# A change to a kernel

A Trainium2 kernel in Tile for eight cores. Each change is traced through the code before it is run; then its result is given, and at the end why.

## The reference

~~~python
import numpy as np
import jax
import jax.numpy as jnp
def _softmax(x, axis=-1):
    return jax.nn.softmax(x, axis=axis)
def _gelu(x):
    return jax.nn.gelu(x, approximate=True)
def _silu(x):
    return jax.nn.silu(x)
def _sigmoid(x):
    return jax.nn.sigmoid(x)
def _layernorm(x, axis=-1, eps=1e-05):
    m = jnp.mean(x, axis=axis, keepdims=True)
    v = jnp.var(x, axis=axis, keepdims=True)
    return (x - m) / jnp.sqrt(v + eps)
def _scatter_add(tgt, idx, src, axis=0):
    return tgt.at[idx].add(src)
def _segment_sum(src, seg, n):
    return jax.ops.segment_sum(src, seg, n)
kernel_name = 'mk_seq_postln_d1_jaxref_r8_3b742f'
def setup_float32(seed: int=0):
    np.random.seed(seed)
    _w = jnp.asarray
    def _L0_attn_setup():
        import jax, jax.numpy as jnp
        import numpy as np
        D_MODEL = 128
        N_HEADS = 16
        D_HEAD = D_MODEL // N_HEADS
        GN_EPS = 1e-05
        key = jax.random.key(0)
        ks = jax.random.split(key, 5)
        B, T = (2, 256)
        s = 1.0 / np.sqrt(D_MODEL)
        x = jax.random.normal(ks[0], (B, T, D_MODEL), dtype=jnp.float32)
        W_q = jax.random.normal(ks[1], (D_MODEL, D_MODEL), dtype=jnp.float32) * s
        W_k = jax.random.normal(ks[2], (D_MODEL, D_MODEL), dtype=jnp.float32) * s
        W_v = jax.random.normal(ks[3], (D_MODEL, D_MODEL), dtype=jnp.float32) * s
        W_o = jax.random.normal(ks[4], (D_MODEL, D_MODEL), dtype=jnp.float32) * s
        gn_weight = jnp.ones((D_MODEL,), dtype=jnp.float32)
        gn_bias = jnp.zeros((D_MODEL,), dtype=jnp.float32)
        return {'x': x, 'W_q': W_q, 'W_k': W_k, 'W_v': W_v, 'W_o': W_o, 'gn_weight': gn_weight, 'gn_bias': gn_bias}
    _L0_attn_in = _L0_attn_setup()
    def _L0_ffn_setup():
        import jax, jax.numpy as jnp
        import numpy as np
        TOP_K = 2
        NUM_EXPERTS = 8
        DIM = 128
        HIDDEN = 352
        BS, SLEN = (2, 128)
        def _grouped_ffn(x, w1, w2, w3, counts):
            num_experts = w1.shape[0]
            ends = jnp.cumsum(counts)
            starts = ends - counts
            t = jnp.arange(x.shape[0])
            out = jnp.zeros((x.shape[0], w2.shape[-1]), x.dtype)
            for e in range(num_experts):
                m = ((t >= starts[e]) & (t < ends[e])).astype(x.dtype)[:, None]
                xe = x * m
                h = jax.nn.silu(xe @ w1[e]) * (xe @ w3[e])
                out = out + h @ w2[e] * m
            return out
        key = jax.random.key(0)
        k = jax.random.split(key, 5)
        std = 0.02
        return {'x': jax.random.normal(k[0], (BS, SLEN, DIM), jnp.float32), 'gate_w': jax.random.normal(k[1], (NUM_EXPERTS, DIM), jnp.float32) * std, 'expert_bias': jnp.zeros((NUM_EXPERTS,), jnp.float32), 'w1': jax.random.normal(k[2], (NUM_EXPERTS, DIM, HIDDEN), jnp.float32) * std, 'w2': jax.random.normal(k[3], (NUM_EXPERTS, HIDDEN, DIM), jnp.float32) * std, 'w3': jax.random.normal(k[4], (NUM_EXPERTS, DIM, HIDDEN), jnp.float32) * std}
    _L0_ffn_in = _L0_ffn_setup()
    _d = {'L0_attn_x': _L0_attn_in['x'], 'L0_attn_W_q': _L0_attn_in['W_q'], 'L0_attn_W_k': _L0_attn_in['W_k'], 'L0_attn_W_v': _L0_attn_in['W_v'], 'L0_attn_W_o': _L0_attn_in['W_o'], 'L0_attn_gn_weight': _L0_attn_in['gn_weight'], 'L0_attn_gn_bias': _L0_attn_in['gn_bias'], 'L0_ffn_gate_w': _L0_ffn_in['gate_w'], 'L0_ffn_expert_bias': _L0_ffn_in['expert_bias'], 'L0_ffn_w1': _L0_ffn_in['w1'], 'L0_ffn_w2': _L0_ffn_in['w2'], 'L0_ffn_w3': _L0_ffn_in['w3']}
    _x0 = _d['L0_attn_x']
    _d['L0_attn_x'] = jax.random.normal(jax.random.fold_in(jax.random.key(0), 1), (2, 1024, 128), dtype=_x0.dtype)
    del _x0
    return _d
def reference_float32(L0_attn_x, L0_attn_W_q, L0_attn_W_k, L0_attn_W_v, L0_attn_W_o, L0_attn_gn_weight, L0_attn_gn_bias, L0_ffn_gate_w, L0_ffn_expert_bias, L0_ffn_w1, L0_ffn_w2, L0_ffn_w3):
    def _L0_attn_ref(x, W_q, W_k, W_v, W_o, gn_weight, gn_bias):
        import jax, jax.numpy as jnp
        import numpy as np
        D_MODEL = 128
        N_HEADS = 16
        D_HEAD = D_MODEL // N_HEADS
        GN_EPS = 1e-05
        B, T, _ = x.shape
        H, Dh = (N_HEADS, D_HEAD)
        q = (x @ W_q.T).reshape(B, T, H, Dh)
        k = (x @ W_k.T).reshape(B, T, H, Dh)
        v = (x @ W_v.T).reshape(B, T, H, Dh)
        gammas = jnp.asarray([1.0 - 2.0 ** (-5.0 - i) for i in range(H)], dtype=jnp.float32)
        idx = jnp.arange(T, dtype=jnp.float32)
        diff = idx[:, None] - idx[None, :]
        decay = jnp.where(diff >= 0, gammas[:, None, None] ** jnp.maximum(diff, 0.0), 0.0)
        scale = jnp.sqrt(jnp.asarray(Dh, dtype=x.dtype))
        qk = jnp.einsum('bthd,bshd->bhts', q, k)
        attn = qk * decay[None] / scale
        y = jnp.einsum('bhts,bshd->bthd', attn, v)
        yg = y.transpose(0, 2, 3, 1)
        mean = yg.mean(axis=(2, 3), keepdims=True)
        var = yg.var(axis=(2, 3), keepdims=True)
        yn = (yg - mean) / jnp.sqrt(var + GN_EPS)
        yn = yn * gn_weight.reshape(1, H, Dh, 1) + gn_bias.reshape(1, H, Dh, 1)
        y = yn.transpose(0, 3, 1, 2).reshape(B, T, H * Dh)
        return y @ W_o.T
    def _L0_ffn_ref(x, gate_w, expert_bias, w1, w2, w3):
        import jax, jax.numpy as jnp
        import numpy as np
        TOP_K = 2
        NUM_EXPERTS = 8
        DIM = 128
        HIDDEN = 352
        BS, SLEN = (2, 128)
        def _grouped_ffn(x, w1, w2, w3, counts):
            num_experts = w1.shape[0]
            ends = jnp.cumsum(counts)
            starts = ends - counts
            t = jnp.arange(x.shape[0])
            out = jnp.zeros((x.shape[0], w2.shape[-1]), x.dtype)
            for e in range(num_experts):
                m = ((t >= starts[e]) & (t < ends[e])).astype(x.dtype)[:, None]
                xe = x * m
                h = jax.nn.silu(xe @ w1[e]) * (xe @ w3[e])
                out = out + h @ w2[e] * m
            return out
        bs, slen, dim = x.shape
        num_experts = gate_w.shape[0]
        xf = x.reshape(bs * slen, dim)
        scores = jax.nn.softmax((xf @ gate_w.T).astype(jnp.float32), axis=-1)
        _, sel = jax.lax.top_k(scores + expert_bias, TOP_K)
        top_scores = jnp.take_along_axis(scores, sel, axis=1).reshape(-1)
        sel_flat = sel.reshape(-1)
        counts = jnp.zeros((num_experts,), jnp.int32).at[sel_flat].add(1)
        order = jnp.argsort(sel_flat, stable=True)
        top_scores_sorted = top_scores[order]
        token_idx = order // TOP_K
        routed = xf[token_idx] * top_scores_sorted[:, None].astype(xf.dtype)
        routed_out = _grouped_ffn(routed, w1, w2, w3, counts)
        out = jnp.zeros_like(xf).at[token_idx].add(routed_out)
        return out.reshape(bs, slen, dim)
    x = L0_attn_x
    x = _layernorm(x + _L0_attn_ref(x, L0_attn_W_q, L0_attn_W_k, L0_attn_W_v, L0_attn_W_o, L0_attn_gn_weight, L0_attn_gn_bias), axis=-1)
    x = _layernorm(x + _L0_ffn_ref(x, L0_ffn_gate_w, L0_ffn_expert_bias, L0_ffn_w1, L0_ffn_w2, L0_ffn_w3), axis=-1)
    return x
_drawn_inputs = setup_float32
def setup_float32(seed=0):
    import zlib
    import numpy as np
    out = dict(_drawn_inputs(seed))
    spreads = {'L0_attn_gn_weight': (1.0, 0.2),
     'L0_attn_gn_bias': (0.0, 0.1),
     'L0_ffn_expert_bias': (0.0, 0.8)}
    factors = {'L0_ffn_gate_w': 8.0, 'L0_ffn_w1': 8.0, 'L0_ffn_w2': 8.0, 'L0_ffn_w3': 8.0}
    for name, (base, spread) in spreads.items():
        noise = np.random.default_rng([zlib.crc32(name.encode()), seed]).standard_normal(out[name].shape)
        drawn = base * np.exp(spread * noise) if base else spread * noise
        out[name] = jnp.asarray(drawn.astype(out[name].dtype))
    for name, factor in factors.items():
        out[name] = (out[name] * factor).astype(out[name].dtype)
    return out
def setup_inputs():
    return {k: jnp.asarray(v).astype(jnp.bfloat16) for k, v in setup_float32(0).items()}
def reference(**inputs):
    out = reference_float32(**{k: v.astype(jnp.float32) for k, v in inputs.items()})
    return jax.tree.map(lambda v: v.astype(jnp.bfloat16), out)
~~~

## The kernel

This version passes the check below.

~~~python
import numpy as np
import ml_dtypes
import concourse.bass as bass
from concourse import mybir
BF = mybir.dt.bfloat16
F32 = mybir.dt.float32
ALU = mybir.AluOpType
ACTF = mybir.ActivationFunctionType
AX = mybir.AxisListType
H, DH, D, E, HID = 16, 8, 128, 8, 352
G8 = [list(range(8))]
def input_shard_spec():
    return {"L0_attn_x": ("core_a", ("core_b", "hbm"), None)}
def _pack(parts):
    cols, off, pos = [], {}, 0
    for name, a in parts:
        b = np.ascontiguousarray(a).view(np.uint16).reshape(128, -1)
        off[name] = (pos, b.shape[1], a.dtype == np.float32)
        pos += b.shape[1]
        cols.append(b)
    return np.ascontiguousarray(np.concatenate(cols, axis=1)).view(np.float32), off
def _consts():
    bf, f4 = ml_dtypes.bfloat16, np.float32
    gam = np.array([1.0 - 2.0 ** (-5.0 - i) for i in range(H)], dtype=np.float64)
    lg = np.log(gam)
    ch = np.arange(D)
    hh = ch // DH
    bm = (hh[:, None] == hh[None, :]).astype(np.float64)
    cm = np.eye(D) - 1.0 / D
    t = np.arange(256)
    dq = np.exp(lg[hh][:, None] * t[None, :])
    qm = ((ch[:, None] % 32) // 8 == np.arange(4)[None, :]).astype(np.float64)
    s = np.arange(128)
    dk = np.exp(-lg[None, None, :] * (s[:, None, None] + 128.0 * np.arange(2)[None, :, None]))
    wt = np.zeros((D, 8, 8))
    for p in range(8):
        for r in range(8):
            if r // 4 == p // 4 and r < p:
                wt[:, p, r] = np.exp(lg[hh] * 256.0 * (p - r))
    ss = np.arange(128) % 64
    cau = (np.arange(64)[None, :] >= ss[:, None]).astype(np.float64)
    t1 = _pack([("dk", dk.reshape(128, 32).astype(f4)), ("qm", qm.astype(f4)), ("dq", dq.astype(bf)), ("bm", bm.astype(bf))])
    t2 = _pack([("wt", wt.reshape(128, 64).astype(f4)), ("gm", (bm / 8192.0).astype(f4)), ("cau", cau.astype(bf)), ("cm", cm.astype(bf))])
    return t1, t2
def bc(ap, axis, n):
    a = ap.unsqueeze(axis)
    sh = list(a.shape)
    sh[axis] = n
    return a.to_broadcast(sh)
def kernel(tc, ins, outs):
    nc = tc.nc
    V, S, P, T, SP = nc.vector, nc.scalar, nc.gpsimd, nc.tensor, nc.sync
    ET = mybir.EngineType
    out = outs[0]
    (t1_np, o1), (t2_np, o2) = _consts()
    t1_d = nc.inline_tensor(t1_np, name="t1_tab")
    t2_d = nc.inline_tensor(t2_np, name="t2_tab")
    pidv = V.partition_id()
    x = ins["L0_attn_x"].rearrange("b t c -> (b t) c")
    with tc.sbuf_pool(name="sb", bufs=1) as sb, tc.psum_pool(name="ps", bufs=1) as ps:
        def st(shape, dt, name):
            return sb.tile(shape, dt, name=name)
        def bank(tag, name, shape=(128, 512), dt=F32):
            return ps.tile(list(shape), dt, name=name, tag=tag)
        ug = st([128, 8, 8], F32, "ug")
        stall = st([128, 8, 4], F32, "stall")
        ev = [st([128, 8, 128], BF, f"ev{i}") for i in range(2)]
        with tc.collective(replica_groups=G8, shared_outs=[ug[:], stall[:], ev[0][:], ev[1][:]], sems=4) as cc, \
                tc.manual_schedule(engines={ET.PE, ET.Activation, ET.DVE, ET.SP}):
            sems = cc.sems
            S.preload_act_table_set("natural_log_exp_and_others")
            xs0 = st([128, 2, 128], BF, "xs0")
            SP.dma_start(out=xs0[:], in_=x.rearrange("(i p) c -> p i c", p=128))
            wr = {k: st([128, 128], BF, "w" + k) for k in "qkvo"}
            t1 = st([128, t1_np.shape[1]], F32, "t1")
            t2 = st([128, t2_np.shape[1]], F32, "t2")
            def tab(tile, off, name):
                p, n, f = off[name]
                a = tile[:, p // 2:(p + n) // 2]
                return a if f else a.bitcast(BF)
            SP.dma_start(out=wr["k"][:], in_=ins["L0_attn_W_k"][:, :])
            SP.dma_start(out=wr["v"][:], in_=ins["L0_attn_W_v"][:, :])
            SP.dma_start(out=t1[:], in_=t1_d[:, :])
            SP.dma_start(out=wr["q"][:], in_=ins["L0_attn_W_q"][:, :])
            SP.dma_start(out=t2[:], in_=t2_d[:, :])
            SP.dma_start(out=wr["o"][:], in_=ins["L0_attn_W_o"][:, :])
            w1 = st([128, 8, HID], BF, "w1")
            w3 = st([128, 8, HID], BF, "w3")
            w2a = st([128, 8, 256], BF, "w2a")
            w2b = st([96, 8, 128], BF, "w2b")
            w1s, w3s, w2 = ins["L0_ffn_w1"].rearrange("e c h -> c e h"), ins["L0_ffn_w3"].rearrange("e c h -> c e h"), ins["L0_ffn_w2"]
            gw = st([8, 128], BF, "gw")
            gn = st([128, 2], BF, "gn")
            eb = st([128, 8], BF, "eb")
            SP.dma_start(out=gw[:], in_=ins["L0_ffn_gate_w"][:, :])
            SP.dma_start(out=gn[:, 0:1], in_=ins["L0_attn_gn_weight"][:].unsqueeze(1))
            SP.dma_start(out=gn[:, 1:2], in_=ins["L0_attn_gn_bias"][:].unsqueeze(1))
            SP.dma_start(out=eb[:], in_=ins["L0_ffn_expert_bias"][:].partition_broadcast(128))
            dk = tab(t1, o1, "dk").rearrange("p (c h) -> p c h", c=2)
            qm, dq, bm = (tab(t1, o1, n) for n in ("qm", "dq", "bm"))
            wtall, gmat, cau, cmat = (tab(t2, o2, n) for n in ("wt", "gm", "cau", "cm"))
            idt = st([128, 128], BF, "idt")
            ident = idt[:]
            P.memset(ident, 1.0)
            P.affine_select(out=ident, in_=ident, compare_op=ALU.is_equal, fill=0.0, base=0, pattern=[[-1, 128]], channel_multiplier=1)
            v4 = st([128, 2, 4, 4, 32], BF, "v4")
            V.memset(v4[:], 0.0)
            epsv = st([128, 2], F32, "epsv")
            V.memset(epsv[:, 0:1], 1e-5 * 1024)
            V.memset(epsv[:, 1:2], 0.0)
            epst = st([128, 1], F32, "epst")
            V.memset(epst[:], 1e-5)
            mh = st([128, 1], F32, "mh")
            V.memset(mh[:], -0.5)
            on = st([128, 128], BF, "on")
            V.memset(on[:], 1.0)
            tpx = bank("b0", "tpx", (128, 2, 128), BF)
            for i in range(2):
                T.transpose(tpx[:, i, :], xs0[:, i, :], ident)
            xT = st([128, 256], BF, "xT")
            V.tensor_copy(xT[:], tpx[:].rearrange("p i c -> p (i c)"))
            wT = st([128, 3, 128], BF, "wT")
            tpw = {}
            for j, k in enumerate("kvq"):
                tpw[k] = bank(f"b{[1, 2, 7][j]}", "tp" + k, (128, 128), BF)
                T.transpose(tpw[k][:], wr[k][:], ident)
                if k != "q":
                    S.activation(wT[:, j, :], tpw[k][:], ACTF.Copy)
            kv = [bank(f"b{3 + i}", f"kv{i}", (128, 256)) for i in range(2)]
            for i in range(2):
                T.matmul(kv[i][:], xT[:, 128 * i:128 * i + 128], wT[:, 0:2, :].rearrange("p a c -> p (a c)"), start=True, stop=True)
            kd = st([128, 2, 128], BF, "kd")
            vb = st([128, 2, 128], BF, "vb")
            for i in range(2):
                V.tensor_tensor(kd[:, i, :].rearrange("p (h d) -> p h d", h=H), kv[i][:, 0:128].rearrange("p (h d) -> p h d", h=H), bc(dk[:, i, :], 2, DH), ALU.mult)
                S.activation(vb[:, i, :], kv[i][:, 128:256], ACTF.Copy, scale=float(8.0 ** -0.5))
            S.activation(wT[:, 2, :], tpw["q"][:], ACTF.Copy)
            for j in range(4):
                P.tensor_copy(v4[:, :, :, j, 8 * j:8 * j + 8], vb[:].rearrange("p c (g r) -> p c g r", g=4)[:, :, :, 8 * j:8 * j + 8])
            up3 = bank("b7", "up3", (128, 128))
            T.matmul(up3[:], kd[:, 0, :], vb[:, 0, :], start=True, stop=False)
            T.matmul(up3[:], kd[:, 1, :], vb[:, 1, :], start=False, stop=True)
            qp = bank("b5", "qp", (128, 256))
            T.matmul(qp[:], wT[:, 2, :], xT[:], start=True, stop=True)
            tk = bank("b6", "tk", (128, 2, 128), BF)
            for i in range(2):
                T.transpose(tk[:, i, :], kd[:, i, :], ident)
            up = bank("b0", "up", (128, 3, 128))
            T.matmul(up[:, 1, :], kd[:, 0, :], vb[:, 0, :], start=True, stop=True)
            T.matmul(up[:, 2, :], kd[:, 0, :], vb[:, 0, :], start=True, stop=False)
            T.matmul(up[:, 2, :], kd[0:64, 1, :], vb[0:64, 1, :], start=False, stop=True)
            T.matmul(up[:, 0, :], kd[0:64, 0, :], vb[0:64, 0, :], start=True, stop=True)
            um = st([128, 128], F32, "um")
            V.tensor_tensor(um[:], up3[:], bm, ALU.mult)
            uc = st([128, 8], F32, "uc")
            V.tensor_reduce(uc[:], um[:].rearrange("p (h d) -> p d h", h=H), AX.X, ALU.add)
            n0 = cc.remote_dma_broadcast_einops(ug[:], uc[:], remote_sem=sems[0], repeat="R p f -> S p R f")
            qd = st([128, 256], BF, "qd")
            V.tensor_tensor(qd[:], qp[:], dq, ALU.mult)
            kT = st([128, 256], BF, "kT")
            S.activation(kT[:], tk[:].rearrange("p i c -> p (i c)"), ACTF.Copy)
            qe = st([128, 4, 256], BF, "qe")
            for j in (0, 1, 2):
                V.tensor_scalar(qe[:, j, :], qd[:], qm[:, j:j + 1], None, op0=ALU.mult)
            S.activation(qe[:, 3, :], qd[:], ACTF.Copy, scale=qm[:, 3:4])
            S.dma_start(out=w1[:, 0:4, :], in_=w1s[:, 0:4, :])
            S.dma_start(out=w3[:, 0:4, :], in_=w3s[:, 0:4, :])
            pg = [bank(f"b{1 + g}", f"pg{g}", (128, 2, 4, 64)) for g in range(4)]
            pb = [st([128, 2, 4, 64], BF, f"pb{g}") for g in range(4)]
            pr = [st([128, 2, 4, 64], BF, f"pr{g}") for g in range(2)]
            for c in range(2):
                for g in range(4):
                    for hf in range(2):
                        o = 128 * c + 64 * hf
                        T.matmul(pg[g][64 * hf:64 * hf + 64, c], kT[32 * g:32 * g + 32, o:o + 64], qe[32 * g:32 * g + 32, :, o:o + 64],
                                 start=True, stop=True, tile_position=(32 * g, 64 * hf))
            cs = st([128, 3, 128], BF, "cs")
            V.tensor_tensor(cs[:], up[:], bc(bm, 1, 3), ALU.mult)
            def pmask(g, src):
                V.tensor_tensor(pb[g][:].rearrange("p c j t -> p (c j) t"), src, bc(cau, 1, 8), ALU.mult)
            for g in (2, 3):
                S.activation(pr[g - 2][:], pg[g][:], ACTF.Copy)
            pmask(0, pg[0][:].rearrange("p c j t -> p (c j) t"))
            pmask(2, pr[0][:].rearrange("p c j t -> p (c j) t"))
            pmask(1, pg[1][:].rearrange("p c j t -> p (c j) t"))
            pmask(3, pr[1][:].rearrange("p c j t -> p (c j) t"))
            y = [bank(f"b{5 + hf}", f"y{hf}", (128, 2, 64)) for hf in range(2)]
            qdv = qd[:].rearrange("p (c f t) -> p c f t", c=2, f=2)
            def ymm(gs):
                for c in range(2):
                    for j in range(4):
                        for g in gs:
                            for hf in range(2):
                                T.matmul(y[hf][32 * g:32 * g + 32, c, :], v4[64 * hf:64 * hf + 64, c, g, j, :], pb[g][64 * hf:64 * hf + 64, c, j, :],
                                         start=(c == 0 and j == 0), stop=False, skip_group_check=True, tile_position=(64 * hf, 32 * g))
            ymm((0, 2))
            ymm((1, 3))
            T.matmul(y[1][:, 0, :], cs[:, 0, :], qdv[:, 0, 1, :], start=False, stop=False, skip_group_check=True)
            T.matmul(y[0][:, 1, :], cs[:, 1, :], qdv[:, 1, 0, :], start=False, stop=False, skip_group_check=True)
            T.matmul(y[1][:, 1, :], cs[:, 2, :], qdv[:, 1, 1, :], start=False, stop=False, skip_group_check=True)
            cc.wait_inc(sems[0], n0, acquire=[ug[:]])
            sw = st([128, 8, 8], F32, "sw")
            V.tensor_tensor(sw[:], ug[:], bc(wtall[:, bass.ds(pidv * 8, 8)], 2, 8), ALU.mult)
            s0 = st([128, 8], F32, "s0")
            V.tensor_reduce(s0[:], sw[:].rearrange("p r d -> p d r"), AX.X, ALU.add)
            sbk = st([128, 16, 8], BF, "sbk")
            V.tensor_tensor(sbk[:], bm.rearrange("p (h d) -> p h d", h=H), bc(s0[:], 1, H), ALU.mult)
            for hf in range(2):
                T.matmul(y[hf][:], sbk[:].rearrange("p h d -> p (h d)"), qdv[:, :, hf, :], start=False, stop=True, skip_group_check=True)
            sg = st([128, 4], F32, "sg")
            ysb = st([128, 2, 2, 64], BF, "ysb")
            jk = st([128, 2, 64], BF, "jk")
            for hf in range(2):
                S.activation(jk[:], y[hf][:], ACTF.Square, accum_out=sg[:, hf:hf + 1])
            for hf in (1, 0):
                V.tensor_scalar(ysb[:, :, hf, :], y[hf][:], 1.0, None, op0=ALU.mult, op1=ALU.add, accum_out=sg[:, 2 + hf:3 + hf])
            n1 = cc.remote_dma_broadcast_einops(stall[:], sg[:], remote_sem=sems[1], repeat="R p f -> S p R f")
            rx = st([128, 144], BF, "rx")
            P.tensor_copy(rx[:, 0:128], cmat)
            gT = st([128, 8], BF, "gT")
            gtp = bank("b0", "gtp", (128, 8), BF)
            T.transpose(gtp[:], gw[:], ident[0:8, 0:8])
            S.activation(gT[:], gtp[:], ACTF.Copy)
            cgp = bank("b7", "cgp", (128, 8))
            T.matmul(cgp[:], cmat, gT[:], start=True, stop=True)
            S.activation(rx[:, 128:136], cgp[:], ACTF.Copy)
            V.tensor_tensor(rx[:, 136:144], cgp[:], rx[:, 128:136], ALU.subtract)
            wo = bank("b0", "wo", (128, 136))
            T.matmul(wo[:, 128:136], wr["o"][:], rx[:, 136:144], start=True, stop=False, skip_group_check=True)
            T.matmul(wo[:], wr["o"][:], rx[:, 0:136], start=False, stop=True, skip_group_check=True)
            woc = st([128, 144], BF, "woc")
            wog = st([128, 144], BF, "wog")
            S.activation(woc[:, 0:136], wo[:], ACTF.Copy)
            V.tensor_tensor(woc[:, 136:144], wo[:, 128:136], woc[:, 128:136], ALU.subtract)
            V.tensor_scalar(wog[:, 0:136], wo[:], gn[:, 0:1], None, op0=ALU.mult)
            V.scalar_tensor_tensor(wog[:, 136:144], wo[:, 128:136], gn[:, 0:1], wog[:, 128:136], op0=ALU.mult, op1=ALU.subtract)
            gnb = st([128, 128], BF, "gnb")
            V.tensor_scalar(gnb[:], on[:], gn[:, 1:2], None, op0=ALU.mult)
            R = [bank(f"b{1 + i}", f"R{i}", (128, 136)) for i in range(2)]
            def racc(i, lhs, rhs, first=False, last=False):
                T.matmul(R[i][:, 128:136], lhs, rhs[:, 136:144], start=first, stop=False, skip_group_check=True)
                T.matmul(R[i][:], lhs, rhs[:, 0:136], start=False, stop=last, skip_group_check=True)
            for i in range(2):
                racc(i, xT[:, 128 * i:128 * i + 128], rx, first=True)
                racc(i, gnb[:], woc)
            mv = bank("b3", "mv", (128, 2))
            T.matmul(mv[:], gmat, epsv[:], start=True, stop=False)
            S.dma_start(out=w1[:, 4:8, :], in_=w1s[:, 4:8, :])
            S.dma_start(out=w3[:, 4:8, :], in_=w3s[:, 4:8, :])
            S.dma_start(out=w2a[:], in_=w2[:, 0:256, :].rearrange("e (p k) d -> p e (k d)", k=2))
            S.dma_start(out=w2b[:], in_=w2[:, 256:352, :].rearrange("e p d -> p e d"))
            cc.wait_inc(sems[1], n1, acquire=[stall[:]])
            red = st([128, 2], F32, "red")
            V.tensor_reduce(red[:], stall[:, bass.ds((pidv // 4) * 4, 4), :].rearrange("p r (f a) -> p f r a", f=2), AX.XY, ALU.add)
            T.matmul(mv[:], gmat, red[:], start=False, stop=True)
            nv = st([128, 1], F32, "nv")
            V.tensor_scalar(nv[:], mv[:, 1:2], mv[:, 1:2], mv[:, 0:1], op0=ALU.mult, op1=ALU.subtract)
            lv = st([128, 1], F32, "lv")
            rs_ = st([128, 1], F32, "rs_")
            S.activation(lv[:], nv[:], ACTF.Ln, scale=-1.0)
            S.activation(rs_[:], lv[:], ACTF.Exp, scale=-0.5)
            yn = st([128, 256], BF, "yn")
            V.tensor_scalar(yn[:], ysb[:].rearrange("p c f t -> p (c f t)"), mv[:, 1:2], rs_[:], op0=ALU.subtract, op1=ALU.mult)
            for i in range(2):
                racc(i, yn[:, 128 * i:128 * i + 128], wog, last=True)
            warm = bank("b7", "warm", (128, 512))
            def heat(n):
                for _ in range(n):
                    T.matmul(warm[:, 0:128], idt[:], on[:], start=True, stop=True, skip_group_check=True)
            heat(12)
            ssq = st([128, 2], F32, "ssq")
            jk2 = st([128, 128], BF, "jk2")
            rsb = st([128, 2, 128], BF, "rsb")
            mx = st([128, 2], F32, "mx")
            le = st([128, 2, 8], F32, "le")
            ex = st([128, 2, 8], F32, "ex")
            den = st([128, 2], F32, "den")
            for i in range(2):
                S.activation(jk2[:], R[i][:, 0:128], ACTF.Square, scale=float(128.0 ** -0.5), accum_out=ssq[:, i:i + 1])
            for i in (1, 0):
                V.tensor_reduce(mx[:, i:i + 1], R[i][:, 128:136], AX.X, ALU.max)
                V.tensor_scalar(le[:, i, :], R[i][:, 128:136], mx[:, i:i + 1], None, op0=ALU.subtract)
                V.tensor_copy(rsb[:, i, :], R[i][:, 0:128])
            lss = st([128, 2], F32, "lss")
            rstd = st([128, 2], F32, "rstd")
            S.activation(lss[:], ssq[:], ACTF.Ln, bias=epst[:])
            S.activation(rstd[:], lss[:], ACTF.Exp, scale=-0.5)
            for i in range(2):
                S.activation(ex[:, i, :], le[:, i, :], ACTF.Exp, scale=rstd[:, i:i + 1], accum_out=den[:, i:i + 1])
            S.preload_act_table(ACTF.Silu)
            bi = st([128, 2, 8], F32, "bi")
            m8 = st([128, 2, 8], F32, "m8")
            sx = st([128, 2, 8], F32, "sx")
            fac = st([128, 2], F32, "fac")
            xn = st([128, 2, 128], BF, "xn")
            x2 = st([128, 2, 128], BF, "x2")
            dg = st([128, 2, 8, 128], BF, "dg")
            xe = st([128, 2, 8, 128], BF, "xe")
            def route(i):
                P.tensor_scalar(x2[:, i, :], rsb[:, i, :], rstd[:, i:i + 1], None, op0=ALU.mult)
                V.reciprocal(fac[:, i:i + 1], den[:, i:i + 1])
                P.tensor_scalar(xn[:, i, :], x2[:, i, :], fac[:, i:i + 1], None, op0=ALU.mult)
                V.scalar_tensor_tensor(bi[:, i, :], eb[:], den[:, i:i + 1], ex[:, i, :], op0=ALU.mult, op1=ALU.add)
                V.max(m8[:, i, :], bi[:, i, :])
                V.scalar_tensor_tensor(sx[:, i, :], bi[:, i, :], m8[:, i, 1:2], ex[:, i, :], op0=ALU.is_ge, op1=ALU.mult)
            def diag(eng, i, e):
                eng.tensor_scalar(dg[:, i, e, :], ident, sx[:, i, e:e + 1], None, op0=ALU.mult)
            def expand(i, pr_, tag):
                xp = bank(tag, "xp", (128, 2, 128))
                T.matmul(xp[:], xn[:, i, :], dg[:, i, 2 * pr_:2 * pr_ + 2, :], start=True, stop=True)
                S.activation(xe[:, i, 2 * pr_:2 * pr_ + 2, :], xp[:], ACTF.Copy)
            route(0)
            for e in range(8):
                diag(V, 0, e)
            for p_ in range(4):
                expand(0, p_, f"b{3 + p_}")
            route(1)
            for e in range(8):
                diag(P, 1, e)
            O = [bank("b7", "O0", (128, 128)), bank("b0", "O1", (128, 128))]
            nblk = 0
            pend = None
            def drain(p):
                i, blk, w, hh, last = p
                for m, (e, k) in enumerate(blk):
                    wd = w2b[:, e, :] if k == 2 else w2a[:, e, 128 * k:128 * k + 128]
                    T.matmul(O[i][:], hh[0:w, m, :], wd, start=False, stop=(last and m == len(blk) - 1))
            def finish_tile(i):
                b6 = st([128, 6], F32, f"b6_{i}")
                b2 = st([128, 2], F32, f"b2_{i}")
                r2 = st([128, 2], F32, f"r2_{i}")
                V.bn_stats(b6[:], O[i][:])
                V.bn_aggr(b2[:], b6[:])
                if i == 0:
                    V.tensor_scalar(r2[:, 0:1], b2[:, 1:2], 1e-5, None, op0=ALU.add)
                    P.tensor_tensor(r2[:, 1:2], r2[:, 0:1], mh[:], ALU.pow)
                else:
                    S.activation(r2[:, 1:2], b2[:, 1:2], ACTF.Abs_reciprocal_sqrt, bias=epst[:])
                fo = st([128, 128], BF, f"fo{i}")
                V.tensor_scalar(fo[:], O[i][:], b2[:, 0:1], r2[:, 1:2], op0=ALU.subtract, op1=ALU.mult)
                n = cc.remote_dma_broadcast_einops(ev[i][:], fo[:], remote_sem=sems[2 + i], repeat="R p f -> S p R f")
                cc.wait_inc(sems[2 + i], n, acquire=[ev[i][:]])
                SP.dma_start(out=out.rearrange("b t c -> (b t) c").rearrange("(r i p) c -> i p r c", r=8, i=2, p=128)[i], in_=ev[i][:])
            for i in range(2):
                T.matmul(O[i][:], ident, x2[:, i, :], start=True, stop=False)
                for q in range(2):
                    blocks = [[(4 * q + a, k) for a in (0, 1) for k in (0, 1)], [(4 * q + a, k) for a in (2, 3) for k in (0, 1)], [(4 * q + a, 2) for a in range(4)]]
                    for bi_, blk in enumerate(blocks):
                        w = 96 if blk[0][1] == 2 else 128
                        par = nblk % 3
                        gp = bank(f"b{1 + 2 * par}", "gp", (128, 4, 128))
                        upp = bank(f"b{2 + 2 * par}", "upp", (128, 4, 128))
                        for dst, wgt in ((gp, w1), (upp, w3)):
                            for m, (e, k) in enumerate(blk):
                                ws = wgt[:, e, 256:352] if k == 2 else wgt[:, e, k:256:2]
                                T.matmul(dst[0:w, m, :], ws, xe[:, i, e, :], start=True, stop=True)
                        sg_ = sb.tile([128, 4, 128], BF, name="sg_", tag="sg_", bufs=3)
                        hh = sb.tile([128, 4, 128], BF, name="hh", tag="hh", bufs=3)
                        last = q == 1 and bi_ == 2
                        hs = [(0, 2), (2, 4)] if (i == 1 and last) else [(0, 4)]
                        for a, b in hs:
                            S.activation(sg_[0:w, a:b], gp[0:w, a:b], ACTF.Silu)
                            V.tensor_tensor(hh[0:w, a:b], upp[0:w, a:b], sg_[0:w, a:b], ALU.mult)
                        if pend is not None:
                            drain(pend)
                            if pend[4]:
                                finish_tile(pend[0])
                        pend = (i, blk, w, hh, last)
                        nblk += 1
                        if i == 0 and nblk in (3, 4, 5, 6):
                            expand(1, nblk - 3, "b0")
            S.preload_act_table(ACTF.Abs_reciprocal_sqrt)
            drain(pend)
            finish_tile(1)
~~~

## The check

Each version is built for the chip and then run in the instruction-level simulator with its race detector on. The run must end, and the outputs must be finite and agree with the reference within bounds. A version can fail by a data race, a semaphore race, a deadlock, NaN or inf, wrong values, a read of memory that it has not written, or a refusal by the build. The simulator fills memory that was never written with NaN and refuses most reads of bytes that still belong to an earlier tile. Tile gives a tile its slot at its first write; tiles of one tag take their slots in the order in which the code first writes them, while other ready work may be reordered; a deadlock over slots is found when the kernel is built. The race detector takes semaphore waits and drains, with what follows from them, as order. Queue order serves between TensorE's matmuls and transposes, except in the row-tile case below; on another engine it does not order a compute instruction's write after an earlier compute instruction's read, whatever the distance. It also counts as data races, when nothing orders them, two engines on one PSUM bank and 32-partition quadrant, reads included; two matmuls from different row tiles of one tiling mode into one bank and quadrant; and two Pool instructions in which different Q7 cores both read or both write the same 16 partitions, the cores being counted from each operand's start partition. A wait on an engine's compute instruction covers its earlier compute instructions. Most reads of SBUF or PSUM bytes last written under another tensor's name are refused, padding included.

## Change 1, to the kernel above

~~~diff
--- before.py
+++ after.py
@@ -119,30 +119,35 @@
                 T.transpose(tpx[:, i, :], xs0[:, i, :], ident)
             xT = st([128, 256], BF, "xT")
             V.tensor_copy(xT[:], tpx[:].rearrange("p i c -> p (i c)"))
-            wT = st([128, 3, 128], BF, "wT")
-            tpw = {}
-            for j, k in enumerate("kvq"):
-                tpw[k] = bank(f"b{[1, 2, 7][j]}", "tp" + k, (128, 128), BF)
-                T.transpose(tpw[k][:], wr[k][:], ident)
-                if k != "q":
-                    S.activation(wT[:, j, :], tpw[k][:], ACTF.Copy)
-            kv = [bank(f"b{3 + i}", f"kv{i}", (128, 256)) for i in range(2)]
-            for i in range(2):
-                T.matmul(kv[i][:], xT[:, 128 * i:128 * i + 128], wT[:, 0:2, :].rearrange("p a c -> p (a c)"), start=True, stop=True)
+            wT = {k: st([128, 128], BF, "wT" + k) for k in "kvq"}
+            def wtrans(k, tag):
+                tpw = bank(tag, "tp" + k, (128, 128), BF)
+                T.transpose(tpw[:], wr[k][:], ident)
+                return tpw
+            tpk = wtrans("k", "b1")
+            S.activation(wT["k"][:], tpk[:], ACTF.Copy)
+            tpv = wtrans("v", "b2")
+            S.activation(wT["v"][:], tpv[:], ACTF.Copy)
+            Kp = bank("b1", "Kp", (128, 2, 128))
+            Vp = bank("b2", "Vp", (128, 2, 128))
+            for dst, k in ((Kp, "k"), (Vp, "v")):
+                for i in range(2):
+                    T.matmul(dst[:, i, :], xT[:, 128 * i:128 * i + 128], wT[k][:], start=True, stop=True)
+            tpq = wtrans("q", "b6")
             kd = st([128, 2, 128], BF, "kd")
             vb = st([128, 2, 128], BF, "vb")
-            for i in range(2):
-                V.tensor_tensor(kd[:, i, :].rearrange("p (h d) -> p h d", h=H), kv[i][:, 0:128].rearrange("p (h d) -> p h d", h=H), bc(dk[:, i, :], 2, DH), ALU.mult)
-                S.activation(vb[:, i, :], kv[i][:, 128:256], ACTF.Copy, scale=float(8.0 ** -0.5))
-            S.activation(wT[:, 2, :], tpw["q"][:], ACTF.Copy)
+            V.tensor_tensor(kd[:].rearrange("p c (h d) -> p (c h) d", h=H), Kp[:].rearrange("p c (h d) -> p (c h) d", h=H),
+                            bc(dk, 2, DH), ALU.mult)
+            S.activation(vb[:], Vp[:], ACTF.Copy, scale=float(8.0 ** -0.5))
+            S.activation(wT["q"][:], tpq[:], ACTF.Copy)
             for j in range(4):
                 P.tensor_copy(v4[:, :, :, j, 8 * j:8 * j + 8], vb[:].rearrange("p c (g r) -> p c g r", g=4)[:, :, :, 8 * j:8 * j + 8])
             up3 = bank("b7", "up3", (128, 128))
             T.matmul(up3[:], kd[:, 0, :], vb[:, 0, :], start=True, stop=False)
             T.matmul(up3[:], kd[:, 1, :], vb[:, 1, :], start=False, stop=True)
             qp = bank("b5", "qp", (128, 256))
-            T.matmul(qp[:], wT[:, 2, :], xT[:], start=True, stop=True)
-            tk = bank("b6", "tk", (128, 2, 128), BF)
+            T.matmul(qp[:], wT["q"][:], xT[:], start=True, stop=True)
+            tk = bank("b3", "tk", (128, 2, 128), BF)
             for i in range(2):
                 T.transpose(tk[:, i, :], kd[:, i, :], ident)
             up = bank("b0", "up", (128, 3, 128))
@@ -150,6 +155,9 @@
             T.matmul(up[:, 2, :], kd[:, 0, :], vb[:, 0, :], start=True, stop=False)
             T.matmul(up[:, 2, :], kd[0:64, 1, :], vb[0:64, 1, :], start=False, stop=True)
             T.matmul(up[:, 0, :], kd[0:64, 0, :], vb[0:64, 0, :], start=True, stop=True)
+            gT = st([128, 8], BF, "gT")
+            gtp = bank("b6", "gtp", (128, 8), BF)
+            T.transpose(gtp[:], gw[:], ident[0:8, 0:8])
             um = st([128, 128], F32, "um")
             V.tensor_tensor(um[:], up3[:], bm, ALU.mult)
             uc = st([128, 8], F32, "uc")
@@ -159,10 +167,15 @@
             V.tensor_tensor(qd[:], qp[:], dq, ALU.mult)
             kT = st([128, 256], BF, "kT")
             S.activation(kT[:], tk[:].rearrange("p i c -> p (i c)"), ACTF.Copy)
+            S.activation(gT[:], gtp[:], ACTF.Copy)
             qe = st([128, 4, 256], BF, "qe")
             for j in (0, 1, 2):
                 V.tensor_scalar(qe[:, j, :], qd[:], qm[:, j:j + 1], None, op0=ALU.mult)
             S.activation(qe[:, 3, :], qd[:], ACTF.Copy, scale=qm[:, 3:4])
+            upr = st([128, 3, 128], BF, "upr")
+            cs = st([128, 3, 128], BF, "cs")
+            S.activation(upr[:], up[:], ACTF.Copy)
+            P.tensor_tensor(cs[:], upr[:], bc(bm, 1, 3), ALU.mult)
             S.dma_start(out=w1[:, 0:4, :], in_=w1s[:, 0:4, :])
             S.dma_start(out=w3[:, 0:4, :], in_=w3s[:, 0:4, :])
             pg = [bank(f"b{1 + g}", f"pg{g}", (128, 2, 4, 64)) for g in range(4)]
@@ -174,16 +187,27 @@
                         o = 128 * c + 64 * hf
                         T.matmul(pg[g][64 * hf:64 * hf + 64, c], kT[32 * g:32 * g + 32, o:o + 64], qe[32 * g:32 * g + 32, :, o:o + 64],
                                  start=True, stop=True, tile_position=(32 * g, 64 * hf))
-            cs = st([128, 3, 128], BF, "cs")
-            V.tensor_tensor(cs[:], up[:], bc(bm, 1, 3), ALU.mult)
-            def pmask(g, src):
-                V.tensor_tensor(pb[g][:].rearrange("p c j t -> p (c j) t"), src, bc(cau, 1, 8), ALU.mult)
+            def pmask(g, src, eng=V):
+                eng.tensor_tensor(pb[g][:].rearrange("p c j t -> p (c j) t"), src[:].rearrange("p c j t -> p (c j) t"), bc(cau, 1, 8), ALU.mult)
             for g in (2, 3):
                 S.activation(pr[g - 2][:], pg[g][:], ACTF.Copy)
-            pmask(0, pg[0][:].rearrange("p c j t -> p (c j) t"))
-            pmask(2, pr[0][:].rearrange("p c j t -> p (c j) t"))
-            pmask(1, pg[1][:].rearrange("p c j t -> p (c j) t"))
-            pmask(3, pr[1][:].rearrange("p c j t -> p (c j) t"))
+            rx = st([128, 144], BF, "rx")
+            P.tensor_copy(rx[:, 0:128], cmat)
+            cgp = bank("b7", "cgp", (128, 8))
+            T.matmul(cgp[:], cmat, gT[:], start=True, stop=True)
+            S.activation(rx[:, 128:136], cgp[:], ACTF.Copy)
+            pmask(0, pg[0])
+            pmask(2, pr[0])
+            V.tensor_tensor(rx[:, 136:144], cgp[:], rx[:, 128:136], ALU.subtract)
+            cc.wait_inc(sems[0], n0, acquire=[ug[:]])
+            sw = st([128, 8, 8], F32, "sw")
+            V.tensor_tensor(sw[:], ug[:], bc(wtall[:, bass.ds(pidv * 8, 8)], 2, 8), ALU.mult)
+            s0 = st([128, 8], F32, "s0")
+            V.tensor_reduce(s0[:], sw[:].rearrange("p r d -> p d r"), AX.X, ALU.add)
+            sbk = st([128, 16, 8], BF, "sbk")
+            V.tensor_tensor(sbk[:], bm.rearrange("p (h d) -> p h d", h=H), bc(s0[:], 1, H), ALU.mult)
+            pmask(1, pg[1])
+            pmask(3, pr[1])
             y = [bank(f"b{5 + hf}", f"y{hf}", (128, 2, 64)) for hf in range(2)]
             qdv = qd[:].rearrange("p (c f t) -> p c f t", c=2, f=2)
             def ymm(gs):
@@ -194,48 +218,32 @@
                                 T.matmul(y[hf][32 * g:32 * g + 32, c, :], v4[64 * hf:64 * hf + 64, c, g, j, :], pb[g][64 * hf:64 * hf + 64, c, j, :],
                                          start=(c == 0 and j == 0), stop=False, skip_group_check=True, tile_position=(64 * hf, 32 * g))
             ymm((0, 2))
+            wo = bank("b0", "wo", (128, 136))
+            T.matmul(wo[:, 128:136], wr["o"][:], rx[:, 136:144], start=True, stop=False, skip_group_check=True)
+            T.matmul(wo[:], wr["o"][:], rx[:, 0:136], start=False, stop=True, skip_group_check=True)
             ymm((1, 3))
-            T.matmul(y[1][:, 0, :], cs[:, 0, :], qdv[:, 0, 1, :], start=False, stop=False, skip_group_check=True)
-            T.matmul(y[0][:, 1, :], cs[:, 1, :], qdv[:, 1, 0, :], start=False, stop=False, skip_group_check=True)
-            T.matmul(y[1][:, 1, :], cs[:, 2, :], qdv[:, 1, 1, :], start=False, stop=False, skip_group_check=True)
-            cc.wait_inc(sems[0], n0, acquire=[ug[:]])
-            sw = st([128, 8, 8], F32, "sw")
-            V.tensor_tensor(sw[:], ug[:], bc(wtall[:, bass.ds(pidv * 8, 8)], 2, 8), ALU.mult)
-            s0 = st([128, 8], F32, "s0")
-            V.tensor_reduce(s0[:], sw[:].rearrange("p r d -> p d r"), AX.X, ALU.add)
-            sbk = st([128, 16, 8], BF, "sbk")
-            V.tensor_tensor(sbk[:], bm.rearrange("p (h d) -> p h d", h=H), bc(s0[:], 1, H), ALU.mult)
             for hf in range(2):
-                T.matmul(y[hf][:], sbk[:].rearrange("p h d -> p (h d)"), qdv[:, :, hf, :], start=False, stop=True, skip_group_check=True)
+                T.matmul(y[hf][:], sbk[:].rearrange("p h d -> p (h d)"), qdv[:, :, hf, :], start=False, stop=False, skip_group_check=True)
+            T.matmul(y[0][:, 1, :], cs[:, 1, :], qdv[:, 1, 0, :], start=False, stop=True, skip_group_check=True)
+            T.matmul(y[1][:, 0, :], cs[:, 0, :], qdv[:, 0, 1, :], start=False, stop=True, skip_group_check=True)
+            T.matmul(y[1][:, 1, :], cs[:, 2, :], qdv[:, 1, 1, :], start=False, stop=True, skip_group_check=True)
             sg = st([128, 4], F32, "sg")
             ysb = st([128, 2, 2, 64], BF, "ysb")
             jk = st([128, 2, 64], BF, "jk")
             for hf in range(2):
                 S.activation(jk[:], y[hf][:], ACTF.Square, accum_out=sg[:, hf:hf + 1])
-            for hf in (1, 0):
-                V.tensor_scalar(ysb[:, :, hf, :], y[hf][:], 1.0, None, op0=ALU.mult, op1=ALU.add, accum_out=sg[:, 2 + hf:3 + hf])
+                V.tensor_scalar(ysb[:, :, 1 - hf, :], y[1 - hf][:], 1.0, None, op0=ALU.mult, op1=ALU.add, accum_out=sg[:, 3 - hf:4 - hf])
             n1 = cc.remote_dma_broadcast_einops(stall[:], sg[:], remote_sem=sems[1], repeat="R p f -> S p R f")
-            rx = st([128, 144], BF, "rx")
-            P.tensor_copy(rx[:, 0:128], cmat)
-            gT = st([128, 8], BF, "gT")
-            gtp = bank("b0", "gtp", (128, 8), BF)
-            T.transpose(gtp[:], gw[:], ident[0:8, 0:8])
-            S.activation(gT[:], gtp[:], ACTF.Copy)
-            cgp = bank("b7", "cgp", (128, 8))
-            T.matmul(cgp[:], cmat, gT[:], start=True, stop=True)
-            S.activation(rx[:, 128:136], cgp[:], ACTF.Copy)
-            V.tensor_tensor(rx[:, 136:144], cgp[:], rx[:, 128:136], ALU.subtract)
-            wo = bank("b0", "wo", (128, 136))
-            T.matmul(wo[:, 128:136], wr["o"][:], rx[:, 136:144], start=True, stop=False, skip_group_check=True)
-            T.matmul(wo[:], wr["o"][:], rx[:, 0:136], start=False, stop=True, skip_group_check=True)
             woc = st([128, 144], BF, "woc")
             wog = st([128, 144], BF, "wog")
             S.activation(woc[:, 0:136], wo[:], ACTF.Copy)
+            V.tensor_scalar(wog[:, 0:136], wo[:], gn[:, 0:1], None, op0=ALU.mult)
             V.tensor_tensor(woc[:, 136:144], wo[:, 128:136], woc[:, 128:136], ALU.subtract)
-            V.tensor_scalar(wog[:, 0:136], wo[:], gn[:, 0:1], None, op0=ALU.mult)
             V.scalar_tensor_tensor(wog[:, 136:144], wo[:, 128:136], gn[:, 0:1], wog[:, 128:136], op0=ALU.mult, op1=ALU.subtract)
             gnb = st([128, 128], BF, "gnb")
             V.tensor_scalar(gnb[:], on[:], gn[:, 1:2], None, op0=ALU.mult)
+            mv = bank("b3", "mv", (128, 2))
+            T.matmul(mv[:], gmat, epsv[:], start=True, stop=False)
             R = [bank(f"b{1 + i}", f"R{i}", (128, 136)) for i in range(2)]
             def racc(i, lhs, rhs, first=False, last=False):
                 T.matmul(R[i][:, 128:136], lhs, rhs[:, 136:144], start=first, stop=False, skip_group_check=True)
@@ -243,8 +251,6 @@
             for i in range(2):
                 racc(i, xT[:, 128 * i:128 * i + 128], rx, first=True)
                 racc(i, gnb[:], woc)
-            mv = bank("b3", "mv", (128, 2))
-            T.matmul(mv[:], gmat, epsv[:], start=True, stop=False)
             S.dma_start(out=w1[:, 4:8, :], in_=w1s[:, 4:8, :])
             S.dma_start(out=w3[:, 4:8, :], in_=w3s[:, 4:8, :])
             S.dma_start(out=w2a[:], in_=w2[:, 0:256, :].rearrange("e (p k) d -> p e (k d)", k=2))
@@ -267,20 +273,21 @@
             def heat(n):
                 for _ in range(n):
                     T.matmul(warm[:, 0:128], idt[:], on[:], start=True, stop=True, skip_group_check=True)
-            heat(12)
+            heat(24)
             ssq = st([128, 2], F32, "ssq")
             jk2 = st([128, 128], BF, "jk2")
-            rsb = st([128, 2, 128], BF, "rsb")
+            jk3 = st([128, 128], BF, "jk3")
+            rsf = st([128, 2, 136], F32, "rsf")
             mx = st([128, 2], F32, "mx")
             le = st([128, 2, 8], F32, "le")
             ex = st([128, 2, 8], F32, "ex")
             den = st([128, 2], F32, "den")
-            for i in range(2):
-                S.activation(jk2[:], R[i][:, 0:128], ACTF.Square, scale=float(128.0 ** -0.5), accum_out=ssq[:, i:i + 1])
-            for i in (1, 0):
-                V.tensor_reduce(mx[:, i:i + 1], R[i][:, 128:136], AX.X, ALU.max)
-                V.tensor_scalar(le[:, i, :], R[i][:, 128:136], mx[:, i:i + 1], None, op0=ALU.subtract)
-                V.tensor_copy(rsb[:, i, :], R[i][:, 0:128])
+            S.activation(jk2[:], R[0][:, 0:128], ACTF.Square, scale=float(128.0 ** -0.5), accum_out=ssq[:, 0:1])
+            V.tensor_copy(rsf[:, 1, :], R[1][:])
+            V.scalar_tensor_tensor(jk3[:], rsf[:, 1, 0:128], 1.0 / 128.0, rsf[:, 1, 0:128], op0=ALU.mult, op1=ALU.mult, accum_out=ssq[:, 1:2])
+            V.tensor_copy(rsf[:, 0, :], R[0][:])
+            V.tensor_reduce(mx[:], rsf[:, :, 128:136], AX.X, ALU.max)
+            V.tensor_tensor(le[:], rsf[:, :, 128:136], bc(mx[:], 2, 8), ALU.subtract)
             lss = st([128, 2], F32, "lss")
             rstd = st([128, 2], F32, "rstd")
             S.activation(lss[:], ssq[:], ACTF.Ln, bias=epst[:])
@@ -291,41 +298,45 @@
             bi = st([128, 2, 8], F32, "bi")
             m8 = st([128, 2, 8], F32, "m8")
             sx = st([128, 2, 8], F32, "sx")
+            cf = st([128, 2, 8], BF, "cf")
             fac = st([128, 2], F32, "fac")
-            xn = st([128, 2, 128], BF, "xn")
             x2 = st([128, 2, 128], BF, "x2")
             dg = st([128, 2, 8, 128], BF, "dg")
             xe = st([128, 2, 8, 128], BF, "xe")
+            for i in range(2):
+                V.tensor_scalar(x2[:, i, :], rsf[:, i, 0:128], rstd[:, i:i + 1], None, op0=ALU.mult)
             def route(i):
-                P.tensor_scalar(x2[:, i, :], rsb[:, i, :], rstd[:, i:i + 1], None, op0=ALU.mult)
+                V.scalar_tensor_tensor(bi[:, i, :], eb[:], den[:, i:i + 1], ex[:, i, :], op0=ALU.mult, op1=ALU.add)
                 V.reciprocal(fac[:, i:i + 1], den[:, i:i + 1])
-                P.tensor_scalar(xn[:, i, :], x2[:, i, :], fac[:, i:i + 1], None, op0=ALU.mult)
-                V.scalar_tensor_tensor(bi[:, i, :], eb[:], den[:, i:i + 1], ex[:, i, :], op0=ALU.mult, op1=ALU.add)
                 V.max(m8[:, i, :], bi[:, i, :])
                 V.scalar_tensor_tensor(sx[:, i, :], bi[:, i, :], m8[:, i, 1:2], ex[:, i, :], op0=ALU.is_ge, op1=ALU.mult)
-            def diag(eng, i, e):
-                eng.tensor_scalar(dg[:, i, e, :], ident, sx[:, i, e:e + 1], None, op0=ALU.mult)
+                V.tensor_scalar(cf[:, i, :], sx[:, i, :], fac[:, i:i + 1], None, op0=ALU.mult)
+            def diag(i, a, b):
+                V.tensor_tensor(dg[:, i, a:b, :], bc(ident, 1, b - a), bc(cf[:, i, a:b], 2, 128), ALU.mult)
             def expand(i, pr_, tag):
                 xp = bank(tag, "xp", (128, 2, 128))
-                T.matmul(xp[:], xn[:, i, :], dg[:, i, 2 * pr_:2 * pr_ + 2, :], start=True, stop=True)
+                T.matmul(xp[:], x2[:, i, :], dg[:, i, 2 * pr_:2 * pr_ + 2, :], start=True, stop=True)
                 S.activation(xe[:, i, 2 * pr_:2 * pr_ + 2, :], xp[:], ACTF.Copy)
             route(0)
-            for e in range(8):
-                diag(V, 0, e)
             for p_ in range(4):
+                diag(0, 2 * p_, 2 * p_ + 2)
                 expand(0, p_, f"b{3 + p_}")
             route(1)
-            for e in range(8):
-                diag(P, 1, e)
+            diag(1, 0, 4)
+            diag(1, 4, 8)
             O = [bank("b7", "O0", (128, 128)), bank("b0", "O1", (128, 128))]
             nblk = 0
-            pend = None
+            pend = []
+            later = []
             def drain(p):
                 i, blk, w, hh, last = p
                 for m, (e, k) in enumerate(blk):
                     wd = w2b[:, e, :] if k == 2 else w2a[:, e, 128 * k:128 * k + 128]
                     T.matmul(O[i][:], hh[0:w, m, :], wd, start=False, stop=(last and m == len(blk) - 1))
-            def finish_tile(i):
+                if last:
+                    stats2(i)
+            ln2 = {}
+            def stats2(i):
                 b6 = st([128, 6], F32, f"b6_{i}")
                 b2 = st([128, 2], F32, f"b2_{i}")
                 r2 = st([128, 2], F32, f"r2_{i}")
@@ -336,6 +347,9 @@
                     P.tensor_tensor(r2[:, 1:2], r2[:, 0:1], mh[:], ALU.pow)
                 else:
                     S.activation(r2[:, 1:2], b2[:, 1:2], ACTF.Abs_reciprocal_sqrt, bias=epst[:])
+                ln2[i] = (b2, r2)
+            def send(i):
+                b2, r2 = ln2[i]
                 fo = st([128, 128], BF, f"fo{i}")
                 V.tensor_scalar(fo[:], O[i][:], b2[:, 0:1], r2[:, 1:2], op0=ALU.subtract, op1=ALU.mult)
                 n = cc.remote_dma_broadcast_einops(ev[i][:], fo[:], remote_sem=sems[2 + i], repeat="R p f -> S p R f")
@@ -355,20 +369,21 @@
                                 ws = wgt[:, e, 256:352] if k == 2 else wgt[:, e, k:256:2]
                                 T.matmul(dst[0:w, m, :], ws, xe[:, i, e, :], start=True, stop=True)
                         sg_ = sb.tile([128, 4, 128], BF, name="sg_", tag="sg_", bufs=3)
-                        hh = sb.tile([128, 4, 128], BF, name="hh", tag="hh", bufs=3)
+                        hh = sb.tile([128, 4, 128], BF, name="hh", tag="hh", bufs=4)
                         last = q == 1 and bi_ == 2
                         hs = [(0, 2), (2, 4)] if (i == 1 and last) else [(0, 4)]
                         for a, b in hs:
                             S.activation(sg_[0:w, a:b], gp[0:w, a:b], ACTF.Silu)
                             V.tensor_tensor(hh[0:w, a:b], upp[0:w, a:b], sg_[0:w, a:b], ALU.mult)
-                        if pend is not None:
-                            drain(pend)
-                            if pend[4]:
-                                finish_tile(pend[0])
-                        pend = (i, blk, w, hh, last)
+                        pend.append((i, blk, w, hh, last))
                         nblk += 1
-                        if i == 0 and nblk in (3, 4, 5, 6):
-                            expand(1, nblk - 3, "b0")
+                        if i == 0 and nblk in (1, 2, 3, 4):
+                            expand(1, nblk - 1, "b0")
+                        if nblk == 10:
+                            send(0)
+                        if len(pend) > 2:
+                            drain(pend.pop(0))
             S.preload_act_table(ACTF.Abs_reciprocal_sqrt)
-            drain(pend)
-            finish_tile(1)
+            while pend:
+                drain(pend.pop(0))
+            send(1)
~~~

### Trace

1. Diff inventory, in order.
   - K/V/Q stage: `wT` becomes three tiles. `kv` becomes `Kp` (b1) and `Vp` (b2), `tpq` moves to b6 and `tk` to b3. Two per-half `kd` products become one, with `bc(dk, 2, DH)`.
   - `gT`/`gtp` move up, with `gtp` in b6. `cs` moves to Pool, from a new SBUF tile `upr`.
   - `rx`, `cgp` (b7) and `wo` (b0) move up. The `sems[0]` wait and `sw`/`s0`/`sbk` move ahead of `pmask(1)`. The closing `y` matmuls are reordered.
   - `mv` moves before `racc`. `heat(24)`. `rsf` (F32) replaces `rsb`, and `jk3` and a DVE sum of squares appear.
   - Routing: `cf` carries the gate, `xn` is gone, `diag` works on several experts.
   - Expert loop: `pend` becomes a list, `hh` gets 4 buffers, and finishing splits into `stats2` and `send`.

2. Banks of the first stage. b1 runs `tpk`, `Kp`, `pg0`; b2 runs `tpv`, `Vp`, `pg1`. `Kp` needs `tpk` read, which `S.activation(wT["k"][:], tpk[:], ...)` does without depending on anything later. Each of `Kp` and `Vp` holds 2 × 128 × 4 = 1024 bytes of a 2048-byte bank. The second `start=True` in the bank (i=1) clears only bits, and the i=0 half is already a complete product, so its data stays.

3. The merged `kd` product. The output is `kd[:].rearrange("p c (h d) -> p (c h) d", h=H)`: `kd` is [128, 2, 128], H=16, so the view is [128, 32, 8]. `Kp` under the same rearrangement is [128, 32, 8] too. The third operand is `bc(dk, 2, DH)`. Is `dk` here the flat [128, 32] table?

4. The line defining it is outside every hunk and so unchanged: `dk = tab(t1, o1, "dk").rearrange("p (c h) -> p c h", c=2)`. Its shape is [128, 2, 16]. `bc` does `a = ap.unsqueeze(axis)` with axis 2, giving [128, 2, 1, 16], then `sh[2] = 8`, giving [128, 2, 8, 16]. The earlier call passed `dk[:, i, :]`, a [128, 16] slice, so axis 2 was appended last and gave [128, 16, 8], equal to its output view. The merged call inserts the axis between c and h instead.

5. Consequence: operands [128, 32, 8] and [128, 32, 8] meet [128, 2, 8, 16]. Rank differs (3 against 4). Elements per partition agree, 32·8 = 2·8·16 = 256, so a count alone would not notice. Element n of the output is (c, h, d) = (n//128, (n%128)//8, n%8); element n of the operand carries head n%16. At n=1 the output wants head 0 and the operand gives head 1, whose decay differs. Read as a flat stream the factors are therefore wrong, and neither reading gives the intended product.

6. Does the build accept unequal shapes on an elementwise operation? The Trainium skill does not say. The kernel's printed lines rearrange an operand whenever shapes would differ, for instance `ysb[:].rearrange("p c f t -> p (c f t)")` to meet `yn[:]` and `tk[:].rearrange("p i c -> p (i c)")` to meet `kT[:]`. Those views would be needless if only counts mattered. A shape check at construction is the likelier outcome, with wrong numbers as the alternative.

7. `cs` on Pool. `P.tensor_tensor(cs[:], upr[:], bc(bm, 1, 3), ALU.mult)` reads `upr`, written by `S.activation(upr[:], up[:], ...)`, and SBUF table `bm`. The Trainium skill's PSUM page bars GpSimd from PSUM; no operand here lies there. Shapes are all [128, 3, 128].

8. b6 and b7 order. `tpq` is read by the `wT["q"]` activation, then `gtp`, read by the `gT` activation, then `y1`. `cgp` in b7 follows `up3`, read by `um` on DVE well before. The PE stream reaches `cgp` after `pg`, and its input `gT` is written on ScalarE before `qe[:, 3]`. No circular wait appears. `wo` in b0 needs `up` read, which `upr` does.

9. Moved wait. `cc.wait_inc(sems[0], n0, acquire=[ug[:]])` still follows the broadcast that yields `n0`, and `sw` still follows the wait. Nothing in the send depends on `pmask(1)`.

10. `y` accumulation. `start=(c == 0 and j == 0)` clears bits per quadrant g; `wo` between the two `ymm` calls is in b0, another bank. `y[0][:, 0, :]` now never gets `stop=True`. By the PSUM page `last_mm` has no observable effect, and `skip_group_check=True` is set, so values survive.

11. Statistics and routing. `rsf[:, 1, :]` is written from `R[1][:]`, both 136 wide, before `jk3` reads it; `mx` follows both copies. `bc(mx[:], 2, 8)` is [128, 2, 8], equal to `le`. `bc(cf[:, i, a:b], 2, 128)` and `bc(ident, 1, b - a)` are both [128, b−a, 128]. Here axis 2 is last, as it should be, unlike step 4.

12. Expert loop. After block index 2 the list holds 3 and index 0 is drained. At nblk=8 (index 7) index 5 is drained, it is `last` for i=0, and `stats2(0)` fills `ln2[0]`. `send(0)` at nblk=10 finds it. At the end indices 10 and 11 drain, then `send(1)`. At most three `hh` tiles are pending, inside 4 buffers. `expand(1, ...)` uses b0 at nblk 1 to 4; `O1` is first written at i=1, after those.

13. Weighing. The mismatched `bc(dk, 2, DH)` lies on every schedule and is met first, when the instruction is constructed. The forecast is a build refusal over operand shapes; if the builder compared only counts, the head decays would be scrambled and the values wrong. The remaining places looked sound.

Verdict before the run: the build refuses it (chance of passing: 4 in 100).

### Result

The version gave wrong values.

~~~text
AssertionError: relative error 6.890582e-01 > 2e-2
assert 0.6890582469260754 < 0.02
~~~

## Trying a fix

Step 5 found it: `bc(dk, 2, DH)` repeats dk before the head axis, so element n takes head n%16 instead of (n%128)//8. The build accepted the shapes; the scrambled decays in `kd` fit relative error 0.689 against 0.02. The operand can be [128, 32, 8], like both other views.

~~~diff
--- before.py
+++ after.py
@@ -138,5 +138,5 @@
             vb = st([128, 2, 128], BF, "vb")
             V.tensor_tensor(kd[:].rearrange("p c (h d) -> p (c h) d", h=H), Kp[:].rearrange("p c (h d) -> p (c h) d", h=H),
-                            bc(dk, 2, DH), ALU.mult)
+                            bc(tab(t1, o1, "dk"), 2, DH), ALU.mult)
             S.activation(vb[:], Vp[:], ACTF.Copy, scale=float(8.0 ** -0.5))
             S.activation(wT["q"][:], tpq[:], ACTF.Copy)
~~~

The flat table is [128, 32] with head fastest, so `bc` appends the repeated axis last and gives [128, 32, 8], equal to both other views; each channel gets its own head's factor. Timing and banks stay as they were. The remaining risk is a second numerical fault hidden by the first, chiefly in the accumulated sum of `jk3` or the gate in `cf`; both look right on recount. Chance of passing: 87 in 100.

The patched version passed the check.

The pass confirms that the operand order was the fault and that the rest of the change gives values within the bound; no hunk was tested alone, and the patched version was not run on a chip. The patch cures the fault: each channel of `kd` gets its own head's factor. The merged product and every other hunk stay, so nothing of the change is given up. The printed code shows no other `bc` call with this slip.

## Why change 1 failed

The rule comes from `bc`: it inserts the repeated axis at a fixed position, so that position has to come after the head axis for the factor to repeat over d. The builder did not refuse the unequal views. The wrong values fit operands walked as flat streams, though the message gives only the relative error and does not show how they were walked.

Before the change the slice `dk[:, i, :]` had one dimension fewer, so axis 2 was already last. On a chip the same patterns would likely do the same harm, but the run does not show it.

The trace in hindsight. Steps 3 to 5 hold and decide the case. Step 6 went wrong: "A shape check at construction is the likelier outcome". It inferred a builder rule from the kernel's habit of rearranging operands, such as `tk[:].rearrange("p i c -> p (i c)")` to meet `kT[:]`. That habit shows how the author writes and does not show what the builder refuses.

What the printed lines did settle was step 5: the counts agree, and the factor order is wrong in a flat reading. That supports wrong values; a refusal needed a check that no printed line shows. Step 13 and the verdict carried that error on, and step 13 kept wrong values as the alternative. The patched version keeps the lines judged in steps 7 to 12 and passed.

To carry over. When per-slice operations are merged into one, rederive the shape of every broadcast helper call, since a fixed axis number means a different place once the operand gains a dimension. Where element counts still agree, do not count on the builder to refuse the mismatch.
